# A change to a kernel

A Trainium2 kernel in raw Bass. Each change is traced through the code before it is run; then its result is given, and at the end why.

## The inputs

From the reference program:

~~~python
kernel_name = 'mk_sandwich_d1_jaxref_r4_4a7449'
_drawn_inputs = setup_inputs
def setup_inputs(seed: int=0):
    np.random.seed(seed)
    _w = jnp.asarray
    def _L0_attn_setup():
        import jax, jax.numpy as jnp
        import numpy as np
        import math
        HIDDEN = 512
        NUM_HEADS = 16
        HEAD_SIZE = HIDDEN // NUM_HEADS
        BATCH = 2
        SEQ = 512
        key = jax.random.key(seed)
        k_x, k_wq, k_bq, k_wo, k_bo = jax.random.split(key, 5)
        scale_in = 1.0 / math.sqrt(HIDDEN)
        return {'x': jax.random.normal(k_x, (BATCH, SEQ, HIDDEN), dtype=jnp.float32), 'Wqkv': jax.random.normal(k_wq, (HIDDEN, 3 * HIDDEN), dtype=jnp.float32) * scale_in, 'bqkv': jax.random.normal(k_bq, (3 * HIDDEN,), dtype=jnp.float32) * 0.01, 'Wo': jax.random.normal(k_wo, (HIDDEN, HIDDEN), dtype=jnp.float32) * scale_in, 'bo': jax.random.normal(k_bo, (HIDDEN,), dtype=jnp.float32) * 0.01}
    _L0_attn_in = _L0_attn_setup()
    def _L0_ffn_setup():
        import jax, jax.numpy as jnp
        import numpy as np
        ZERO_POINT = 128.0
        def _dequant(wq, scale):
            return (wq.astype(jnp.float32) - ZERO_POINT) * scale[:, None]
        key = jax.random.key(seed)
        ks = jax.random.split(key, 7)
        H, I = (512, 2048)
        B, S = (2, 512)
        hidden_state = jax.random.normal(ks[0], (B, S, H), dtype=jnp.float32)
        gate_w = jax.random.randint(ks[1], (I, H), 0, 64, dtype=jnp.int32)
        up_w = jax.random.randint(ks[2], (I, H), 0, 64, dtype=jnp.int32)
        down_w = jax.random.randint(ks[3], (H, I), 0, 64, dtype=jnp.int32)
        gate_scale = jax.random.uniform(ks[4], (I,), dtype=jnp.float32) * 0.02
        up_scale = jax.random.uniform(ks[5], (I,), dtype=jnp.float32) * 0.02
        down_scale = jax.random.uniform(ks[6], (H,), dtype=jnp.float32) * 0.02
        return {'hidden_state': hidden_state, 'gate_w': gate_w, 'gate_scale': gate_scale, 'up_w': up_w, 'up_scale': up_scale, 'down_w': down_w, 'down_scale': down_scale}
    _L0_ffn_in = _L0_ffn_setup()
    _d = {'L0_attn_x': _L0_attn_in['x'], 'L0_attn_Wqkv': _L0_attn_in['Wqkv'], 'L0_attn_bqkv': _L0_attn_in['bqkv'], 'L0_attn_Wo': _L0_attn_in['Wo'], 'L0_attn_bo': _L0_attn_in['bo'], 'L0_ffn_gate_w': _L0_ffn_in['gate_w'], 'L0_ffn_gate_scale': _L0_ffn_in['gate_scale'], 'L0_ffn_up_w': _L0_ffn_in['up_w'], 'L0_ffn_up_scale': _L0_ffn_in['up_scale'], 'L0_ffn_down_w': _L0_ffn_in['down_w'], 'L0_ffn_down_scale': _L0_ffn_in['down_scale']}
    _x0 = _d['L0_attn_x']
    _d['L0_attn_x'] = jax.random.normal(jax.random.fold_in(jax.random.key(seed), 1), (4, 1024, 512), dtype=_x0.dtype)
    del _x0
    return _d
def setup_inputs(seed=0):
    import zlib
    import numpy as np
    out = dict(_drawn_inputs(seed))
    spreads = {}
    factors = {}
    for name, (base, spread) in spreads.items():
        noise = np.random.default_rng([zlib.crc32(name.encode()), seed]).standard_normal(out[name].shape)
        drawn = base * np.exp(spread * noise) if base else spread * noise
        out[name] = jnp.asarray(drawn.astype(out[name].dtype))
    for name, factor in factors.items():
        out[name] = (out[name] * factor).astype(out[name].dtype)
    return out
~~~

## The kernel

This version passes the check below. Parts that the changes do not touch are left out, as marked.

~~~python
from contextlib import ExitStack
import concourse.bass as bass
from concourse import mybir
from concourse.alu_op_type import AluOpType as ALU
F32 = mybir.dt.float32
F32R = mybir.dt.float32r
F16 = mybir.dt.float16
BF16 = mybir.dt.bfloat16
I32 = mybir.dt.int32
ACT = mybir.ActivationFunctionType
AX = mybir.AxisListType
B, S, D = 4, 1024, 512
NH, HD = 16, 32
I = 2048
EPS = 1e-5
NG = 4 * B
XS = 1024.0
T = 4096.0
MROW = 32768.0
# ... lines 20 to 22 left out
class Queues:
# ... lines 24 to 29 left out
    def op(self, eng, fn, *waits):
        t = Tok(eng)
        for w in waits:
            if w is not None:
                w.used = True
        self.q[eng].append((fn, [w for w in waits if w is not None], t))
        return t
# ... lines 37 to 40 left out
    def dma(self, stream, out, in_, *waits):
        self.n[stream] += 16
        t = Tok(stream, self.n[stream])
        s = self.sem[stream]
        self.q["sp"].append((lambda e: e.dma_start(out, in_).then_inc(s, 16), [w for w in waits if w is not None], None))
        for w in waits:
            if w is not None:
                w.used = True
        return t
# ... lines 50 to 56 left out
    def run(self, eng, e):
        seen = {}
        for fn, waits, t in self.q[eng]:
            need = {}
            for w in waits:
# ... lines 62 to 69 left out
class Ring:
    def __init__(self, bufs):
        self.bufs, self.last, self.i = bufs, [()] * len(bufs), 0
    def take(self):
        k = self.i % len(self.bufs)
        self.i += 1
        return k, self.bufs[k], self.last[k]
    def free(self, k, *toks):
        self.last[k] = toks
def build(nc, x, wqkv, bqk, bqkv, wo, bo, wg, wu, gs, us, wd, ds, out):
    ctx = ExitStack()
    with ctx:
        Q = Queues(nc, ctx)
        op, dma = Q.op, Q.dma
        base = (nc.sbuf_base + 63) // 64 * 64
        end = nc.sbuf_usable_end
        class Map:
            def __init__(self, at):
                self.at = at
            def __call__(self, name, shape, dt):
# ... lines 90 to 94 left out
                assert self.at <= end, (name, self.at, end)
                return t
        fence = ctx.enter_context(nc.sbuf_tensor("fence", [128, (end - base) // 4 - 32], F32))
        A = Map(base)
        a0 = A.at
        W = [A(f"w{p}", [128, 4, 1536], F16) for p in "hl"]
        xT = [A(f"xT{p}", [128, 4, S], F16) for p in "hl"]
        stage = A("stage", [128, 2, 2, S], F16)
        V0 = A("v0", [128, 8, 512], F32)
        a1 = A.at
        V = [V0, A("v1", [128, 8, 512], F32)]
        a2 = A.at
        packs = [[A(f"{c}pack{i}", [128, 4, S], F16) for c in "qk"] for i in range(2)]
        Pt = A("pt", [128, 3, 4, 512], F32)
        tq = A("tq", [128, 2, 512], F32)
        a3 = A.at
        WO = [A(f"wo{p}", [128, 4, 512], F16) for p in "hl"]
        atT = [A(f"at{p}", [128, 4, S], F16) for p in "hl"]
# ... lines 113 to 123 stand in the diff
        ident = A("ident", [128, 128], F32)
        id16 = A("id16", [128, 128], F16)
        low = A("low", [128, 128], F16)
        upp = A("upp", [128, 128], F16)
        ones = A("ones", [128, 32], F32)
        onesb = A("onesb", [128, 128], BF16)
        mcol = A("mcol", [128, 2, 48], F32)
        mt = A("mt", [32, 128], F32)
        mt16 = A("mt16", [32, 2, 128], F16)
        bcol = A("bcol", [128, 8], F32)
        abcol = A("abcol", [128, 8], F32)
        nrm = A("nrm", [128, 64], F32)
        half = A("half", [128, 8], F32)
        st = A("st", [128, 3, 6], F32)
        mv = A("mv", [128, 6, 2], F32)
        rs = A("rs", [128, 6, 2], F32)
        gsc = A("gsc", [128, 16], F32)
        usc = A("usc", [128, 16], F32)
        raw = A("raw", [128, 2, 1024], I32)
        Bm = Map(a0)
        GU = Bm("gu", [128, 4, 2, I], F16)
        WD = Bm("wd", [128, 16, 512], F32R)
        assert Bm.at <= a1
        R0 = Map(a2)
        wraw = R0("wraw", [128, 4, 1536], F32)
        woraw = R0("woraw", [128, 4, 512], F32)
        braw = R0("braw", [128, 1536], F32)
# ... lines 151 to 157 stand in the diff
        hh = Bm("hh", [128, 4, 512], F32R)
        hl = Bm("hl", [128, 4, 512], F32R)
        ds_b = Bm("ds_b", [128, 512], F32)
        yy = Bm("yy", [128, 4, 512], F32)
# ... lines 162 to 168 stand in the diff
        NUM, DEN = ps[:, 6, :], ps[:, 7, :]
        s_w = [Q.stream(f"d_w{i}") for i in range(6)]
        s_raw = [Q.stream(f"d_raw{i}") for i in range(2)]
        s_x = [Q.stream(f"d_x{i}") for i in range(2)]
        s_xr = [Q.stream(f"d_xr{i}") for i in range(2)]
        s_p = [Q.stream(f"d_p{i}") for i in range(2)]
        s_m = [Q.stream(f"d_m{i}") for i in range(2)]
        s_o1 = [Q.stream(f"d_o1{i}") for i in range(2)]
        s_o2 = [Q.stream(f"d_o2{i}") for i in range(2)]
        s_i = [Q.stream(f"d_i{i}") for i in range(2)]
        s_out = [Q.stream(f"d_out{i}") for i in range(4)]
        s_st = {}
        c0 = op("pool", lambda e: e.memset(ident[:], 0.0))
        t_id = op("pool", lambda e: e.affine_select(out=ident[:], in_=ident[:], compare_op=ALU.not_equal, fill=1.0,
                                                    base=0, pattern=[[-1, 128]], channel_multiplier=1), c0)
        c1 = op("pool", lambda e: e.memset(id16[:], 0.0))
        t_i16 = op("pool", lambda e: e.affine_select(out=id16[:], in_=id16[:], compare_op=ALU.not_equal, fill=MROW,
# ... lines 186 to 193 left out
        t_onesb = op("pool", lambda e: e.memset(onesb[:], 1.0))
        op("pool", lambda e: e.memset(half[:, 0:6], -0.5))
        t_half = op("pool", lambda e: e.memset(half[:, 6:8], 0.5))
        xload = {}
        def load_x(t):
            k = t % 2
            xload[t] = dma(s_x[k], xin[:, k, :], xf[t * 128:(t + 1) * 128, :], *xin_free[k])
        xin_free = [(), ()]
# ... lines 202 to 215 stand in the diff
        def layernorm_stats(src, slot, scale, *waits):
            m = mv_i[0] % 6
            mv_i[0] += 1
            a = op("dve", lambda e: e.bn_stats(st[:, slot, :], src), *waits)
            b = op("dve", lambda e: e.bn_aggr(mv[:, m, :], st[:, slot, :]), a)
            c = op("pool", lambda e: e.tensor_scalar(rs[:, m, 0:1], mv[:, m, 1:2], EPS, scale ** -2, ALU.add, ALU.mult), b)
            d = op("pool", lambda e: e.tensor_tensor(rs[:, m, 1:2], rs[:, m, 0:1], half[:, 0:1], ALU.pow), c, t_half)
            return m, d
# ... lines 224 to 305 stand in the diff
        tq_free = [(), ()]
        tq_i = [0]
        def qk(n, m, j):
            b, g = divmod(n, 4)
            kb, bk, fr = banks.take()
            f = m * 512 + g * 128
            for i, (a, w) in enumerate(TERMS):
                for c in range(4):
                    mm = op("pe", lambda e, a=a, w=w, c=c, i=i: e.matmul(
                        bk, W[w][:, c, f:f + 128], xT[a][:, c, j * 512:(j + 1) * 512],
                        start=i == 0 and c == 0, stop=i == 2 and c == 3), t_W[m], xT_w[b * 8 + j * 4 + 3], *fr)
            s = tq_i[0] % 2
# ... lines 318 to 324 stand in the diff
            banks.free(kb, t)
            l = op("pool", lambda e: e.tensor_tensor(stage[:, m, 1, j * 512:(j + 1) * 512], tq[:, s, :], hi,
                                                     ALU.subtract), h, t)
            tq_free[s] = (l,)
            st_w[(n, m, j)] = l
            return mm
        pack_w = {}
        def load_packs(n, *free):
            i = n % 2
            for m, parts in ((0, (0, 0, 1)), (1, (0, 1, 0))):
                for h in range(4):
                    for r, p in enumerate(parts):
                        t = dma(s_p[i], packs[i][m][32 * r:32 * r + 32, h, :], stage[32 * h:32 * h + 32, m, p, :],
                                st_w[(n, m, 1)], *free)
            pack_w[n] = t
            stage_free[0] = (t,)
        v_w = {}
        v_free = [(), ()]
        def vproj(t):
            b, tt = divmod(t, 8)
            kb, bk, fr = banks.take()
            for i, (a, w) in enumerate(TERMS):
                for c in range(4):
                    mm = op("pe", lambda e, a=a, w=w, c=c, i=i: e.matmul(
                        bk, xT[a][:, c, tt * 128:(tt + 1) * 128], W[w][:, c, 1024:1536],
                        start=i == 0 and c == 0, stop=i == 2 and c == 3), t_W[2], xT_w[t], *fr)
            v = op("dve", lambda e: e.scalar_tensor_tensor(out=V[b % 2][:, tt, :], in0=bk, scalar=c_v, in1=bv_b[:],
                                                           op0=ALU.mult, op1=ALU.add), mm, t_c, *v_free[b % 2])
            banks.free(kb, v)
            v_w[t] = v
            return mm
# ... lines 356 to 359 left out
        def mjobs(n):
            lots = []
            for first in (0, 512):
                lots.append([(h, first // 128, first, 128) for h in range(4)])
                for h in (0, 2):
                    lots.append([(h, first // 128 + 1, first, 256), (h + 1, first // 128 + 1, first, 256)])
                for h in range(4):
                    lots.append([(h, first // 128 + 2, first, 384)])
                    lots.append([(h, first // 128 + 3, first, 512)])
            for h in range(4):
                for qb in range(4, 8):
                    lots.append([(h, qb, 0, 512)])
            return [lambda lot=lot: mjob(n, lot) for lot in lots]
        def mjob(n, lot):
            i = n % 2
            qp, kp = packs[i]
            kb, bk, fr = banks.take()
            at = 0
            for h, qb, k0, w in lot:
                diag = k0 + w == (qb + 1) * 128
                mm = op("pe", lambda e, h=h, qb=qb, k0=k0, w=w, at=at, diag=diag: e.matmul(
                    bk[:, at:at + w], qp[0:96, h, qb * 128:(qb + 1) * 128], kp[0:96, h, k0:k0 + w],
                    start=True, stop=not diag), pack_w[n], *fr)
                if diag:
                    mm = op("pe", lambda e, w=w, at=at: e.matmul(
# ... lines 385 to 388 left out
            col = h0 * 8 + qb if k0 == 0 else 32 + h0 * 4 + qb - 4
# ... lines 390 to 396 left out
        def mrows(n):
# ... lines 398 to 401 left out
            kb, bk, fr = banks.take()
            t = op("pe", lambda e: e.transpose(bk[0:32, 0:128], mcol[:, i, 0:32], ident[:]), c, *fr)
            mc_free[i] = (t,)
            f = op("dve", lambda e: e.tensor_scalar(mt[:], bk[0:32, 0:128], -1.0 / MROW, None, ALU.mult), t, *mt_free[0])
            banks.free(kb, f)
            g = op("dve", lambda e: e.tensor_copy(mt16[:, 0, :], mt[:]), f)
            l = op("dve", lambda e: e.tensor_tensor(mt16[:, 1, :], mt[:], mt16[:, 0, :], ALU.subtract), g)
            for p in range(2):
                d = dma(s_m[i], packs[i][0][96 + p:97 + p, :, :].rearrange("o h (q t) -> o (h q) t", q=8),
                        mt16[:, p, :], g, l)
            mt_free[0] = (d,)
            m_w[n] = d
        P = Ring([Pt[:, s, :, :] for s in range(3)])
        last_s = {}
        nd_free = [()]
        at_w = {}
        at_free = [()]
        def scores(n, j, kb):
            qp, kp = packs[n % 2]
            off = max(0, kb - 4 * j) * 128
            ks, pt, frp = P.take()
            ex = []
            for h in range(4):
                kk, bk, fr = banks.take()
                diag = kb >= 4 * j
                mm = op("pe", lambda e, h=h, bk=bk: e.matmul(
                    bk[:, off:512], kp[0:98, h, kb * 128:(kb + 1) * 128], qp[0:98, h, j * 512 + off:(j + 1) * 512],
                    start=True, stop=not diag), m_w[n], pack_w[n], t_k1[n % 2], *fr)
                if diag:
                    mm = op("pe", lambda e, bk=bk: e.matmul(bk[:, off:off + 128], upp[:], id16[:], start=False,
                                                           stop=True), t_upp)
                x = op("act", lambda e, h=h, bk=bk: e.activation(pt[:, h, off:512], bk[:, off:512], ACT.Exp, scale=esc),
                       mm, t_c, *frp)
                banks.free(kk, x)
                ex.append(x)
            last_s[n] = mm
            return n, j, kb, off, ks, pt, ex
        def weigh(step):
            n, j, kb, off, ks, pt, ex = step
            b, g = divmod(n, 4)
            first, last = kb == 0, kb == 4 * j + 3
            fr = nd_free[0] if first else ()
            for h in range(4):
                v = V[b % 2][:, kb, g * 128 + 32 * h:g * 128 + 32 * h + 32]
                op("pe", lambda e, h=h, v=v: e.matmul(NUM[32 * h:32 * h + 32, off:512], v, pt[:, h, off:512],
                                                      start=first, stop=last), ex[h], v_w[b * 8 + kb], *fr)
            for h in range(4):
                mm = op("pe", lambda e, h=h: e.matmul(DEN[32 * h:32 * h + 32, off:512], ones[:], pt[:, h, off:512],
                                                      start=first, stop=last), t_ones)
            P.free(ks, mm)
            if not last:
                return
# ... lines 454 to 468 stand in the diff
            at_w[(b, j)] = l_
            if g == 3 and j == 1:
                v_free[b % 2] = (mm,)
        atf_free = [()]
        xr_w = {}
# ... lines 474 to 481 stand in the diff
            xr_w[t] = dma(s_xr[k], xr[:, k, :], xf[t * 128:(t + 1) * 128, :], *xr_free[k])
        def woproj(t):
            b, tt = divmod(t, 8)
            k = t % 2
            if tt == 0:
                load_xr(t)
            if tt < 7:
                load_xr(t + 1)
            kb, bk, fr = banks.take()
            for i, (a, w) in enumerate(TERMS):
                for c in range(4):
                    mm = op("pe", lambda e, a=a, w=w, c=c, i=i: e.matmul(
                        bk, atT[a][:, c, tt * 128:(tt + 1) * 128], WO[w][:, c, :],
                        start=i == 0 and c == 0, stop=i == 2 and c == 3), t_W[3], at_w[(b, tt // 4)], *fr)
            if tt == 7:
                at_free[0] = (mm,)
# ... lines 498 to 504 stand in the diff
            xr_free[k] = (a,)
            store[t, 1] = dma(s_o1[k], x1d[t * 128:(t + 1) * 128, :], x1[:, k, :], a)
            xr2[t] = layernorm_stats(x1[:, k, :], 2, XS, a)
# ... lines 508 to 531 stand in the diff
        t_wd = [None]
        def load_ffn(which, c, free):
            k = raw_i[0] % 2
            raw_i[0] += 1
            if which < 4:
                m, half_ = divmod(which, 2)
                src = (wg, wu)[m][c * 128:(c + 1) * 128, half_ * 1024:(half_ + 1) * 1024]
                dst = GU[:, c, m, half_ * 1024:(half_ + 1) * 1024]
                ra = raw[:, k, :]
            else:
                src = wd.rearrange("(c p) n -> p c n", p=128)[:, 2 * c:2 * c + 2, :]
                dst = WD[:, 2 * c:2 * c + 2, :]
                ra = raw[:, k, :].rearrange("p (c n) -> p c n", c=2)
            d = dma(s_raw[k], ra, src, *raw_free[k])
            t = op("pool" if which % 2 else "dve",
                   lambda e: e.tensor_scalar(dst, ra, -128.0, 1.0, ALU.add, ALU.mult), d, *free)
            raw_free[k] = (t,)
            if which < 4:
# ... lines 550 to 589 stand in the diff
                    plans.append(spread([lambda t=t: vj(t) for t in range(8 * b + 8, 8 * b + 16)], [0, 1, 2, 4, 6, 8, 10]))
            if n == NG - 2:
                jobs = [lambda w=w, c=c: load_ffn(w, c, (lastread[0],)) for c in range(4) for w in range(4)]
                plans.append(spread(jobs, list(range(0, 12))))
            if n == NG - 1:
                jobs = [lambda c=c: load_ffn(4 + c % 2, c, (lastread[0], v_free[0][0], stage_free[0][0])) for c in range(8)]
                plans.append(spread(jobs, list(range(0, 12))))
# ... lines 597 to 604 stand in the diff
                if pend is not None:
                    weigh(pend)
                pend = cur
            if n + 1 < NG:
                mrows(n + 1)
            if n + 2 < NG:
                for m in range(2):
                    for j in range(2):
                        lastread[0] = qk(n + 2, m, j)
                load_packs(n + 2, last_s[n])
        weigh(pend)
        tail = pend[6] + [P.last[pend[4]][0], last_s[NG - 1]]
        in_w = {}
# ... lines 618 to 626 stand in the diff
        s_ds = Q.stream("d_ds")
# ... lines 628 to 642 stand in the diff
        yy_free = [()] * 4
        hw = {}
        def gate_up(n):
            Tt, i = divmod(n, 16)
            k = Tt % 2
            bks = []
            for m in range(2):
                kb, bk, fr = gub.take()
# ... lines 651 to 657 stand in the diff
            if i == 15:
                in_free[k] = (mm,)
            (kg, bg, mg), (ku, bu, mu) = bks
            s = n % 2
            a = op("act", lambda e: e.activation(sg[:, s, :], bg, ACT.Silu, scale=gsx[:, i:i + 1]), mg, t_gs,
                   *sg_free[s])
            gub.free(kg, a)
            h = op("dve", lambda e: e.scalar_tensor_tensor(out=hf[:, s, :], in0=bu, scalar=usx[:, i:i + 1],
                                                           in1=sg[:, s, :], op0=ALU.mult, op1=ALU.mult),
                   mu, a, t_us, *hf_free[s])
            gub.free(ku, h)
            sg_free[s] = (h,)
            q = n % 4
            u = op("act", lambda e: e.activation(hh[:, q, :], hf[:, s, :], ACT.Copy), h, *h_free[q])
            l = op("dve", lambda e: e.tensor_tensor(hl[:, q, :], hf[:, s, :], hh[:, q, :].bitcast(F32),
                                                    ALU.subtract), u)
            hf_free[s] = (l,)
            hw[n] = l
        t_us = op("dve", lambda e: e.tensor_scalar(usc[:], usc[:], 1.0 / XS, None, ALU.mult), d_b)
        t_gs = op("dve", lambda e: e.tensor_scalar(gsc[:], gsc[:], 1.0 / XS, None, ALU.mult), d_b)
        gsx, usx = gsc, usc
        def down(n):
            Tt, i = divmod(n, 16)
            q = n % 4
            for s in range(4):
# ... lines 683 to 689 stand in the diff
                    finish(Tt, s, mm)
                    later.append(lambda s=s: finish2(Tt, s))
            h_free[q] = (mm,)
# ... lines 693 to 699 stand in the diff
        def finish2(Tt, s):
            k = Tt % 2
            m, r = layernorm_stats(yy[:, s, :], 0, 1.0, yw[s])
            z = op("dve", lambda e: e.tensor_scalar(yy[:, s, :], yy[:, s, :], mv[:, m, 0:1], rs[:, m, 1:2],
                                                    ALU.subtract, ALU.mult), r)
            a = op("dve", lambda e: e.tensor_tensor(yy[:, s, :], yy[:, s, :], x1in[:, k, s, :], ALU.add), z, in_w[Tt])
            in_free[k] = in_free[k] + (a,)
            t = Tt * 4 + s
            yy_free[s] = (dma(s_out[s], of[t * 128:(t + 1) * 128, :], yy[:, s, :], a),)
            if s == 3 and Tt + 2 < 8:
# ... lines 710 to 715 stand in the diff
            if later and n % 2 or n > 128:
                later.pop(0)()
            while n > 128 and later:
                later.pop(0)()
        Q.q["sp"].append((lambda e: None, [yy_free[s][0] for s in range(4)] + [store[30, 1], store[31, 1], store[30, 2], store[31, 2]], None))
        Q.count()
        block = ctx.enter_context(nc.Block())
        @block.tensor
        def _(e):
            Q.run("pe", e)
        @block.scalar
        def _(e):
            Q.run("act", e)
        @block.vector
        def _(e):
            Q.run("dve", e)
        @block.gpsimd
        def _(e):
            Q.run("pool", e)
        @block.sync
        def _(e):
# ... lines 737 to 764 left out
~~~

## The check

Each version is built for the chip and then run in the instruction-level simulator with its race detector on. The run must end, and the outputs must be finite and agree with the reference within bounds. A version can fail by a data race, a semaphore race, a deadlock, NaN or inf, wrong values, a read of memory that it has not written, or a refusal by the build. The simulator fills memory that was never written with NaN and refuses most reads of bytes that still belong to an earlier tile.

## Change 1, to the kernel above

~~~diff
--- before.py
+++ after.py
@@ -113,11 +113,10 @@
         atf = A("atf", [128, 512], F32)
         rec = A("rec", [128, 512], F32)
         xin = A("xin", [128, 2, 512], F32)
-        xn = A("xn", [128, 512], F32)
+        xn = A("xn", [128, 2, 512], F32)
         xr = A("xr", [128, 2, 512], F32)
         yt = A("yt", [128, 512], F32)
         x1 = A("x1", [128, 2, 512], F32)
-        xn2 = A("xn2", [128, 512], F32)
         x2s = A("x2s", [128, 2, 2, 4, 128], F16)
         bo_b = A("bo_b", [128, 512], F32)
         bv_b = A("bv_b", [128, 512], F32)
@@ -151,7 +150,7 @@
         R1 = Map(a1)
         sq = R1("sq", [128, 4, 2048], BF16)
         Bm = Map(a1)
-        x2in = Bm("x2in", [128, 2, 2, 4, 512], F16)
+        x2in = Bm("x2in", [128, 2, 4, 2, 4, 128], F16)
         x1in = Bm("x1in", [128, 2, 4, 512], F32)
         sg = Bm("sg", [128, 2, 512], F32)
         hf = Bm("hf", [128, 2, 512], F32)
@@ -162,7 +161,7 @@
         assert Bm.at <= a3, (Bm.at, a3)
         ps = ctx.enter_context(nc.psum_tensor("ps", [128, 8, 512], F32))
         x1d = nc.dram_tensor("x1d", (B * S, D), F32, kind="Internal").ap()
-        x2d = nc.dram_tensor("x2d", (2, 4, 128, B * S), F16, kind="Internal").ap()
+        x2d = nc.dram_tensor("x2d", (B * S // 128, 128, 1024), F16, kind="Internal").ap()
         xf = x.rearrange("b s d -> (b s) d")
         of = out.rearrange("b s d -> (b s) d")
         banks = Ring([ps[:, i, :] for i in range(6)])
@@ -202,14 +201,15 @@
         load_x(0)
         load_x(1)
         wv = wqkv.rearrange("(c p) n -> p c n", p=128)
-        d_w = [dma(s_w[c], wraw[:, c, :], wv[:, c, :]) for c in range(4)]
+        d_w = [dma(s_w[m], wraw[:, :, m * 512:(m + 1) * 512], wv[:, :, m * 512:(m + 1) * 512]) for m in range(2)]
         dma(s_w[4], braw[:], bqkv.partition_broadcast(128))
-        dma(s_w[4], bcol[:], bqk)
-        dma(s_w[4], bo_b[:], bo.partition_broadcast(128))
-        dma(s_w[4], gsc[:], gs)
-        dma(s_w[4], usc[:], us)
-        d_b = dma(s_w[4], bv_b[:], bqkv[1024:1536].partition_broadcast(128))
-        d_wo = dma(s_w[5], woraw[:], wo.rearrange("(c p) n -> p c n", p=128))
+        d_b0 = dma(s_w[4], bcol[:], bqk)
+        d_w.append(dma(s_w[2], wraw[:, :, 1024:1536], wv[:, :, 1024:1536]))
+        d_w.append(dma(s_w[3], woraw[:], wo.rearrange("(c p) n -> p c n", p=128)))
+        dma(s_w[5], bo_b[:], bo.partition_broadcast(128))
+        dma(s_w[5], gsc[:], gs)
+        dma(s_w[5], usc[:], us)
+        d_b = dma(s_w[5], bv_b[:], bqkv[1024:1536].partition_broadcast(128))
         xstat = {}
         st_free = [None] * 3
         mv_i = [0]
@@ -224,82 +224,117 @@
         t_W = {}
         xT_w = {}
         xT_r = []
-        xn_free = [()]
-        def ln1(t):
-            k, col = t % 2, (t % 8) * 128
-            m, r = layernorm_stats(xin[:, k, :], 0, XS, xload[t])
-            a = op("dve", lambda e: e.tensor_scalar(xn[:], xin[:, k, :], mv[:, m, 0:1], rs[:, m, 1:2],
-                                                    ALU.subtract, ALU.mult), r, *xn_free[0])
-            xin_free[k] = (a,)
+        xn_free = [(), ()]
+        ln = {}
+        xn_i = [0]
+        def ln1_stats(t):
+            ln[t] = layernorm_stats(xin[:, t % 2, :], 0, XS, xload[t])
+        def normed(src, stat, *waits):
+            m, r = stat
+            k = xn_i[0] % 2
+            xn_i[0] += 1
+            return k, op("dve", lambda e: e.tensor_scalar(xn[:, k, :], src, mv[:, m, 0:1], rs[:, m, 1:2],
+                                                          ALU.subtract, ALU.mult), r, *xn_free[k], *waits)
+        def turned(k, a):
+            kb, bk, fr = banks.take()
+            for c in range(4):
+                mm = op("pe", lambda e, c=c: e.transpose(bk[:, c * 128:(c + 1) * 128], xn[:, k, c * 128:(c + 1) * 128],
+                                                        ident[:]), a, t_id, *fr)
+            xn_free[k] = (mm,)
+            return kb, bk.rearrange("p (c n) -> p c n", c=4), mm
+        def ln1_norm(t):
+            k, a = normed(xin[:, t % 2, :], ln[t])
+            xin_free[t % 2] = (a,)
             if t + 2 < 32:
                 load_x(t + 2)
-            kb, bk, fr = banks.take()
-            for c in range(4):
-                mm = op("pe", lambda e, c=c: e.transpose(bk[:, c * 128:(c + 1) * 128], xn[:, c * 128:(c + 1) * 128],
-                                                        ident[:]), a, t_id, *fr)
-            xn_free[0] = (mm,)
-            src = bk.rearrange("p (c n) -> p c n", c=4)
+            ln[t] = k, a
+        def ln1_turn(t):
+            col = (t % 8) * 128
+            kb, src, mm = turned(*ln[t])
             h = op("act", lambda e: e.activation(xT[0][:, :, col:col + 128], src, ACT.Copy), mm, *xT_r)
             l = op("dve", lambda e: e.tensor_tensor(xT[1][:, :, col:col + 128], src, xT[0][:, :, col:col + 128],
                                                     ALU.subtract), h)
             banks.free(kb, l)
             xT_w[t] = l
-        for t in range(3):
-            ln1(t)
-        t_sq = []
-        for c in range(4):
-            t_sq.append(op("act", lambda e, c=c: e.activation(sq[:, c, 0:1536], wraw[:, c, :], ACT.Square), d_w[c]))
-        t_sqo = op("act", lambda e: e.activation(sq[:, :, 1536:2048], woraw[:], ACT.Square), d_wo)
-        t_mx = []
-        for m in range(4):
+        def staged(stages, items):
+            n = len(stages)
+            def at(i):
+                for s in reversed(range(n)):
+                    if 0 <= i - s < len(items):
+                        stages[s](items[i - s])
+            return [lambda i=i: at(i) for i in range(len(items) + n - 1)]
+        LN1 = (ln1_stats, ln1_norm, ln1_turn)
+        first_ln = staged(LN1, list(range(8)))
+        for job in first_ln[:4]:
+            job()
+        N_ = lambda a, b: nrm[:, a:b]
+        rawof = lambda m: wraw[:, :, m * 512:(m + 1) * 512] if m < 3 else woraw[:]
+        t_b2 = op("act", lambda e: e.activation(braw[:], braw[:], ACT.Square), d_b0)
+        t_bm = op("dve", lambda e: e.tensor_reduce(N_(4, 7), braw[:].rearrange("p (m n) -> p m n", m=3), AX.X, ALU.max),
+                  t_b2)
+        t_om = {}
+        t_inv = {}
+        def column_norms(m):
+            t_sq = op("act", lambda e: e.activation(sq[:, :, m * 512:(m + 1) * 512], rawof(m), ACT.Square), d_w[m])
             k, bk, fr = banks.take()
             for c in range(4):
-                mm = op("pe", lambda e, c=c, m=m, bk=bk: e.matmul(bk, onesb[:], sq[:, c, m * 512:(m + 1) * 512],
-                                                                 start=c == 0, stop=c == 3),
-                        t_sq[c], t_sqo if m == 3 else None, t_onesb, *fr)
-            t_mx.append(op("dve", lambda e, m=m, bk=bk: e.reduce_max(nrm[:, m:m + 1], bk, AX.X), mm))
-            banks.free(k, t_mx[-1])
-        t_b2 = op("act", lambda e: e.activation(braw[:], braw[:], ACT.Square), d_b)
-        t_bm = op("dve", lambda e: e.tensor_reduce(nrm[:, 4:7], braw[:].rearrange("p (m n) -> p m n", m=3), AX.X, ALU.max), t_b2)
-        N_ = lambda a, b: nrm[:, a:b]
-        p1 = op("pool", lambda e: e.tensor_scalar(N_(8, 12), N_(0, 4), 1e-30, 2.0 ** -26, ALU.max, ALU.mult), t_mx[3])
-        p2 = op("pool", lambda e: e.tensor_tensor(N_(12, 16), N_(8, 12), half[:, 0:4], ALU.pow), p1, t_half)
-        p3 = op("pool", lambda e: e.tensor_scalar(N_(22, 25), N_(0, 3), float(D), None, ALU.mult), t_mx[3])
-        p4 = op("pool", lambda e: e.tensor_tensor(N_(16, 19), N_(22, 25), N_(4, 7), ALU.add), p3, t_bm)
-        p5 = op("pool", lambda e: e.tensor_scalar(N_(25, 27), N_(16, 18), 2.0 / T ** 2, 2.0 ** -16, ALU.mult, ALU.max), p4)
-        p6 = op("pool", lambda e: e.tensor_scalar(N_(27, 28), N_(18, 19), 2.0 / 2.0 ** 26, 1e-30, ALU.mult, ALU.max), p4)
-        p7 = op("pool", lambda e: e.tensor_tensor(N_(19, 22), N_(25, 28), half[:, 0:3], ALU.pow), p5, p6)
-        v1 = op("dve", lambda e: e.reciprocal(N_(28, 32), N_(12, 16)), p2)
-        v2 = op("dve", lambda e: e.reciprocal(N_(40, 43), N_(19, 22)), p7)
-        v3 = op("dve", lambda e: e.scalar_tensor_tensor(out=N_(32, 34), in0=N_(28, 30), scalar=1.0 / XS, in1=N_(19, 21),
-                                                        op0=ALU.mult, op1=ALU.mult), v1, v2)
-        v4 = op("dve", lambda e: e.tensor_scalar(N_(34, 35), N_(30, 31), 1.0 / XS, None, ALU.mult), v1)
-        v5 = op("dve", lambda e: e.tensor_tensor(N_(35, 36), N_(31, 32), N_(42, 43), ALU.mult), v1, v2)
-        v6 = op("dve", lambda e: e.scalar_tensor_tensor(out=N_(36, 37), in0=N_(40, 41), scalar=float(HD) ** -0.5,
-                                                        in1=N_(41, 42), op0=ALU.mult, op1=ALU.mult), v2)
-        op("dve", lambda e: e.tensor_scalar(abcol[:, 0:4], bcol[:, 0:4], N_(19, 20), None, ALU.mult), d_b, p7)
-        t_c = op("dve", lambda e: e.tensor_scalar(abcol[:, 4:8], bcol[:, 4:8], N_(20, 21), None, ALU.mult), d_b, p7)
+                mm = op("pe", lambda e, c=c: e.matmul(bk, onesb[:], sq[:, c, m * 512:(m + 1) * 512],
+                                                      start=c == 0, stop=c == 3), t_sq, t_onesb, *fr)
+            mx = op("dve", lambda e: e.reduce_max(N_(m, m + 1), bk, AX.X), mm)
+            banks.free(k, mx)
+            p1 = op("pool", lambda e: e.tensor_scalar(N_(8 + m, 9 + m), N_(m, m + 1), 1e-30, 2.0 ** -26,
+                                                      ALU.max, ALU.mult), mx)
+            t_om[m] = op("pool", lambda e: e.tensor_tensor(N_(12 + m, 13 + m), N_(8 + m, 9 + m), half[:, 0:1], ALU.pow),
+                         p1, t_half)
+            t_inv[m] = op("dve", lambda e: e.reciprocal(N_(28 + m, 29 + m), N_(12 + m, 13 + m)), t_om[m])
+            if m == 3:
+                return
+            p3 = op("pool", lambda e: e.tensor_scalar(N_(22 + m, 23 + m), N_(m, m + 1), float(D), None, ALU.mult), mx)
+            p4 = op("pool", lambda e: e.tensor_tensor(N_(16 + m, 17 + m), N_(22 + m, 23 + m), N_(4 + m, 5 + m),
+                                                      ALU.add), p3, t_bm)
+            sc_, lo_ = (2.0 / T ** 2, 2.0 ** -16) if m < 2 else (2.0 / 2.0 ** 26, 1e-30)
+            p5 = op("pool", lambda e: e.tensor_scalar(N_(25 + m, 26 + m), N_(16 + m, 17 + m), sc_, lo_,
+                                                      ALU.mult, ALU.max), p4)
+            p7 = op("pool", lambda e: e.tensor_tensor(N_(19 + m, 20 + m), N_(25 + m, 26 + m), half[:, 0:1], ALU.pow), p5)
+            t_al[m] = p7
+            t_ial[m] = op("dve", lambda e: e.reciprocal(N_(40 + m, 41 + m), N_(19 + m, 20 + m)), p7)
+        t_al = {}
+        t_ial = {}
+        t_q = {}
+        def qk_scale(m):
+            op("dve", lambda e: e.scalar_tensor_tensor(out=N_(32 + m, 33 + m), in0=N_(28 + m, 29 + m), scalar=1.0 / XS,
+                                                       in1=N_(19 + m, 20 + m), op0=ALU.mult, op1=ALU.mult),
+               t_inv[m], t_al[m])
+            t_q[m] = op("dve", lambda e: e.tensor_scalar(abcol[:, 4 * m:4 * m + 4], bcol[:, 4 * m:4 * m + 4],
+                                                         N_(19 + m, 20 + m), None, ALU.mult), d_b0, t_al[m])
+        def vo_scale():
+            op("dve", lambda e: e.scalar_tensor_tensor(out=N_(36, 37), in0=N_(40, 41), scalar=float(HD) ** -0.5,
+                                                       in1=N_(41, 42), op0=ALU.mult, op1=ALU.mult), t_ial[0], t_ial[1])
+            op("dve", lambda e: e.tensor_scalar(N_(34, 35), N_(30, 31), 1.0 / XS, None, ALU.mult), t_inv[2])
+            return op("dve", lambda e: e.tensor_tensor(N_(35, 36), N_(31, 32), N_(42, 43), ALU.mult), t_inv[3], t_ial[2])
         c_v, c_o, esc, beta = N_(34, 35), N_(35, 36), N_(36, 37), N_(21, 22)
         def split(m):
             src = wraw[:, :, m * 512:(m + 1) * 512] if m < 3 else woraw[:]
             dst = [w[:, :, m * 512:(m + 1) * 512] if m < 3 else w[:] for w in (W if m < 3 else WO)]
             om = N_(12 + m, 13 + m)
             for c in range(4):
-                a = op("act", lambda e, c=c: e.activation(dst[0][:, c, :], src[:, c, :], ACT.Copy, scale=om), p2)
+                a = op("act", lambda e, c=c: e.activation(dst[0][:, c, :], src[:, c, :], ACT.Copy, scale=om), t_om[m])
                 t_W[m] = op("dve", lambda e, c=c: e.scalar_tensor_tensor(out=dst[1][:, c, :], in0=src[:, c, :], scalar=om,
                                                                         in1=dst[0][:, c, :], op0=ALU.mult,
                                                                         op1=ALU.subtract), a)
             return t_W[m]
+        column_norms(0)
+        first_ln[4]()
+        column_norms(1)
+        first_ln[5]()
+        qk_scale(0)
         split(0)
-        ln1(3)
-        ln1(4)
+        first_ln[6]()
+        first_ln[7]()
+        qk_scale(1)
         split(1)
-        ln1(5)
-        ln1(6)
-        ln1(7)
-        split(2)
-        prep = split(3)
-        t_k1 = [op("dve", lambda e, i=i: e.memset(packs[i][1][96:98, :, :], MROW), prep) for i in range(2)]
+        first_ln[8]()
+        first_ln[9]()
         TERMS = ((0, 0), (1, 0), (0, 1))
         stage_free = [()]
         st_w = {}
@@ -318,7 +353,7 @@
             tq_i[0] += 1
             hi = stage[:, m, 0, j * 512:(j + 1) * 512]
             h = op("act", lambda e: e.activation(hi, bk, ACT.Identity, scale=N_(32 + m, 33 + m),
-                                                 bias=abcol[:, 4 * m + g:4 * m + g + 1]), mm, t_c, *stage_free[0])
+                                                 bias=abcol[:, 4 * m + g:4 * m + g + 1]), mm, t_q[m], *stage_free[0])
             t = op("dve", lambda e: e.tensor_scalar(tq[:, s, :], bk, N_(32 + m, 33 + m),
                                                     abcol[:, 4 * m + g:4 * m + g + 1], ALU.mult, ALU.add),
                    mm, h, *tq_free[s])
@@ -454,15 +489,19 @@
             dn = op("act", lambda e: e.activation(rec[:], DEN, ACT.Copy), mm, *atf_free[0])
             nm = op("dve", lambda e: e.tensor_scalar(atf[:], NUM, beta, None, ALU.mult), mm, *atf_free[0])
             nd_free[0] = (nm, dn)
-            late_jobs.append(lambda: normalise(n, j, mm, dn, nm))
+            late_jobs.extend([lambda c=c: invert(c, dn) for c in range(4)])
+            late_jobs.append(lambda: normalise(n, j, mm, nm))
             if n == NG - 1 and j == 1:
-                late_jobs.pop()()
+                while late_jobs:
+                    late_jobs.pop(0)()
         late_jobs = []
-        def normalise(n, j, mm, dn, nm):
+        def invert(c, dn):
+            late_w[0] = op("dve", lambda e: e.reciprocal(rec[:, c * 128:c * 128 + 128], rec[:, c * 128:c * 128 + 128]), dn)
+        late_w = [None]
+        def normalise(n, j, mm, nm):
             b, g = divmod(n, 4)
             cols = slice(j * 512, (j + 1) * 512)
-            r = op("dve", lambda e: e.reciprocal(rec[:], rec[:]), dn)
-            a = op("dve", lambda e: e.tensor_tensor(atf[:], atf[:], rec[:], ALU.mult), nm, r)
+            a = op("dve", lambda e: e.tensor_tensor(atf[:], atf[:], rec[:], ALU.mult), nm, late_w[0])
             h_ = op("pool", lambda e: e.tensor_copy(atT[0][:, g, cols], atf[:]), a, *at_free[0])
             l_ = op("pool", lambda e: e.tensor_tensor(atT[1][:, g, cols], atf[:], atT[0][:, g, cols], ALU.subtract), h_)
             atf_free[0] = (l_,)
@@ -474,8 +513,6 @@
         xr_free = [(), ()]
         x1_free = [(), ()]
         x2_free = [(), ()]
-        yt_free = [()]
-        xn2_free = [()]
         store = {}
         def load_xr(t):
             k = t % 2
@@ -498,7 +535,11 @@
             y = op("dve", lambda e: e.scalar_tensor_tensor(out=yt[:], in0=bk, scalar=c_o, in1=bo_b[:], op0=ALU.mult,
                                                            op1=ALU.add), mm, t_c)
             banks.free(kb, y)
-            m, r = layernorm_stats(yt[:], 1, 1.0, y)
+            st1[t] = layernorm_stats(yt[:], 1, 1.0, y)
+        st1 = {}
+        def residual(t):
+            k = t % 2
+            m, r = st1[t]
             z = op("dve", lambda e: e.tensor_scalar(x1[:, k, :], yt[:], mv[:, m, 0:1], rs[:, m, 1:2], ALU.subtract,
                                                     ALU.mult), r, *x1_free[k])
             a = op("dve", lambda e: e.tensor_tensor(x1[:, k, :], x1[:, k, :], xr[:, k, :], ALU.add), z, xr_w[t])
@@ -508,24 +549,15 @@
         xr2 = {}
         def turn2(t):
             k = t % 2
-            m, r = xr2[t]
-            a = op("dve", lambda e: e.tensor_scalar(xn2[:], x1[:, k, :], mv[:, m, 0:1], rs[:, m, 1:2], ALU.subtract,
-                                                    ALU.mult), r, *xn2_free[0])
+            kx, a = normed(x1[:, k, :], xr2[t])
             x1_free[k] = (a, store[t, 1])
-            kb, bk, fr = banks.take()
-            for c in range(4):
-                mm = op("pe", lambda e, c=c: e.transpose(bk[:, c * 128:(c + 1) * 128], xn2[:, c * 128:(c + 1) * 128],
-                                                        ident[:]), a, *fr)
-            xn2_free[0] = (mm,)
-            src = bk.rearrange("p (c n) -> p c n", c=4)
+            kb, src, mm = turned(kx, a)
             h = op("act", lambda e: e.activation(x2s[:, k, 0, :, :], src, ACT.Copy), mm, *x2_free[k])
             l = op("dve", lambda e: e.tensor_tensor(x2s[:, k, 1, :, :], src, x2s[:, k, 0, :, :], ALU.subtract), h)
             banks.free(kb, l)
-            for p in range(2):
-                d = dma(s_o2[k], x2d[p, :, :, t * 128:(t + 1) * 128].rearrange("c p n -> p c n"), x2s[:, k, p, :, :],
-                        h, l)
-            x2_free[k] = (d,)
-            store[t, 2] = d
+            store[t, 2] = dma(s_o2[k], x2d[t], x2s[:, k, :, :, :].rearrange("p a c n -> p (a c n)"), h, l)
+            x2_free[k] = (store[t, 2],)
+        WOJ = (woproj, residual, turn2)
         raw_i = [0]
         raw_free = [(), ()]
         t_gu = {}
@@ -550,40 +582,43 @@
                 t_gu[which, c] = t
             else:
                 t_wd.append(t)
-        for n in range(2):
-            for m in range(2):
-                for j in range(2):
-                    last = qk(n, m, j)
-            if n == 0:
-                load_packs(0, prep)
-                for t in range(8):
-                    last = vproj(t)
-            else:
-                load_packs(1, prep)
-        for job in mjobs(0):
+        lastread = [None]
+        for m, j in ((0, 0), (0, 1), (1, 0), (1, 1)):
+            qk(0, m, j)
+        column_norms(2)
+        column_norms(3)
+        t_c = vo_scale()
+        split(2)
+        prep = split(3)
+        t_k1 = [op("dve", lambda e, i=i: e.memset(packs[i][1][96:98, :, :], MROW), prep) for i in range(2)]
+        load_packs(0, prep)
+        for t in range(4):
+            vproj(t)
+        for m, j in ((0, 0), (0, 1), (1, 0), (1, 1)):
+            qk(1, m, j)
+        load_packs(1, prep)
+        for i, job in enumerate(mjobs(0)):
             job()
+            if i % 8 == 7:
+                lastread[0] = vproj(4 + i // 8)
         mrows(0)
-        xT_r[:] = []
         def spread(jobs, slots):
             out_ = {s: [] for s in range(12)}
             for i, jb in enumerate(jobs):
                 out_[slots[i * len(slots) // len(jobs)]].append(jb)
             return out_
         pend = None
-        lastread = [None]
         for n in range(NG):
             b, g = divmod(n, 4)
             plans = []
             if g == 0 and b > 0:
-                wos = [lambda t=t: woproj(t) for t in range(8 * b - 8, 8 * b)]
-                plans.append(spread([lambda t=t: turn2(t) for t in range(8 * b - 8, 8 * b)], list(range(1, 5))))
-                plans.append(spread(wos, list(range(0, 4))))
+                plans.append(spread(staged(WOJ, list(range(8 * b - 8, 8 * b))), [0, 0, 1, 1, 2, 2, 3, 3, 4, 5]))
             if n + 1 < NG:
                 plans.append(spread(mjobs(n + 1), list(range(3, 12))))
             if b + 1 < B:
                 if g == 2:
                     xT_r[:] = [lastread[0]]
-                    plans.append(spread([lambda t=t: ln1(t) for t in range(8 * b + 8, 8 * b + 16)], list(range(0, 8))))
+                    plans.append(spread(staged(LN1, list(range(8 * b + 8, 8 * b + 16))), list(range(0, 10))))
                 if g == 3:
                     def vj(t):
                         lastread[0] = vproj(t)
@@ -597,8 +632,9 @@
             steps = [(0, kb) for kb in range(4)] + [(1, kb) for kb in range(8)]
             for s, (j, kb) in enumerate(steps):
                 cur = scores(n, j, kb)
-                if late_jobs:
-                    late_jobs.pop()()
+                for _ in range(2 if len(late_jobs) == 5 else 1):
+                    if late_jobs:
+                        late_jobs.pop(0)()
                 for plan in plans:
                     for jb in plan[s]:
                         jb()
@@ -618,9 +654,9 @@
         in_free = [(), ()]
         def load_in(Tt, *w):
             k = Tt % 2
-            for p in range(2):
-                dma(s_i[k], x2in[:, k, p, :, :], x2d[p, :, :, Tt * 512:(Tt + 1) * 512].rearrange("c p n -> p c n"),
-                    *[store[t, 2] for t in range(4 * Tt, 4 * Tt + 4)], *in_free[k], *w)
+            if True:
+                dma(s_i[k], x2in[:, k, :, :, :, :].rearrange("p s a c n -> p s (a c n)"),
+                    x2d[4 * Tt:4 * Tt + 4].rearrange("s p f -> p s f"), *[store[t, 2] for t in range(4 * Tt, 4 * Tt + 4)], *in_free[k], *w)
             in_w[Tt] = dma(s_i[k], x1in[:, k, :, :],
                            x1d[Tt * 512:(Tt + 1) * 512, :].rearrange("(s p) n -> p s n", p=128),
                            *[store[t, 1] for t in range(4 * Tt, 4 * Tt + 4)])
@@ -628,15 +664,13 @@
         load_in(0, *tail)
         load_in(1, *tail)
         d_ds = dma(s_ds, ds_b[:], ds.partition_broadcast(128), *tail)
-        for t in range(24, 32):
-            woproj(t)
-            if t > 24:
-                turn2(t - 1)
-        turn2(31)
-        gub = Ring([ps[:, i, :] for i in range(4, 8)])
+        gub = Ring([ps[:, i, :] for i in range(4)])
         for i in range(4):
-            gub.free(i, *(banks.last[4 + i] if i < 2 else nd_free[0]))
-        acc_free = [banks.last[i] for i in range(4)]
+            gub.free(i, *banks.last[i])
+        ACC = [ps[:, i, :] for i in range(4, 8)]
+        acc_free = [banks.last[4], banks.last[5], nd_free[0], nd_free[0]]
+        banks = gub
+        tail_jobs = staged(WOJ, list(range(24, 32)))
         h_free = [()] * 4
         sg_free = [(), ()]
         hf_free = [(), ()]
@@ -651,7 +685,7 @@
                 for p in range(2):
                     for c in range(4):
                         mm = op("pe", lambda e, m=m, p=p, c=c, bk=bk: e.matmul(
-                            bk, GU[:, c, m, i * 128:(i + 1) * 128], x2in[:, k, p, c, :],
+                            bk, GU[:, c, m, i * 128:(i + 1) * 128], x2in[:, k, :, p, c, :],
                             start=p == 0 and c == 0, stop=p == 1 and c == 3),
                             in_w[Tt], *[t_gu[w, c] for w in (2 * m, 2 * m + 1)], *fr)
                 bks.append((kb, bk, mm))
@@ -683,7 +717,7 @@
                 for p in range(2):
                     src = (hh, hl)[p]
                     mm = op("pe", lambda e, s=s, src=src, p=p: e.matmul(
-                        ps[:, s, :], src[:, q, s * 128:(s + 1) * 128], WD[:, i, :],
+                        ACC[s], src[:, q, s * 128:(s + 1) * 128], WD[:, i, :],
                         start=i == 0 and p == 0, stop=i == 15 and p == 1), hw[n], *t_wd[1:],
                         *(acc_free[s] if i == 0 else ()))
                 if i == 15:
@@ -693,7 +727,7 @@
         fin_free = [()]
         later = []
         def finish(Tt, s, mm):
-            y = op("dve", lambda e: e.tensor_tensor(yy[:, s, :], ps[:, s, :], ds_b[:], ALU.mult), mm, d_ds, *yy_free[s])
+            y = op("dve", lambda e: e.tensor_tensor(yy[:, s, :], ACC[s], ds_b[:], ALU.mult), mm, d_ds, *yy_free[s])
             acc_free[s] = (y,)
             yw[s] = y
         yw = {}
@@ -710,6 +744,11 @@
                 load_in(Tt + 2)
         for n in range(128 + 2):
             if n < 128:
+                if n == 0:
+                    for job in tail_jobs[:4]:
+                        job()
+                elif n < 7:
+                    tail_jobs[3 + n]()
                 gate_up(n)
             if n >= 2:
                 down(n - 2)
~~~

### Trace

1. The hunks, in order.
- Allocations: `xn` gets two slots and `xn2` goes. `x2in` becomes [128,2,4,2,4,128], with the same bytes. `x2d` becomes (32,128,1024).
- Loads: `wraw` is loaded per matrix on s_w[0..2], and `woraw` on s_w[3]. s_w[4] carries `braw` and `bcol` (`d_b0`). s_w[5] carries `bo_b`, `gsc`, `usc` and `bv_b` (`d_b`).
- LN1 is split into three stages, with `normed` and `turned` shared.
- Norms: `column_norms`, `qk_scale` and `vo_scale` replace one block. `t_c` now comes from `vo_scale`.
- `qk` waits `t_q[m]`.
- The reciprocal becomes four `invert` jobs and then `normalise`, popped one or two per slot.
- woproj, residual and turn2 become staged jobs. `turn2` stores one DMA into `x2d[t]`.
- The prologue is reordered, and vproj(4..7) sit among mjobs(0).
- The slot plans change for WOJ and LN1.
- `load_in` uses one x2 DMA. `gub` takes banks 0..3 and `ACC` takes banks 4..7. Tail jobs run among gate_up(0..6).

2. Is `xn` reused too early? Trip i of `staged` runs stage 2 of item i-2, stage 1 of i-1 and stage 0 of i. Norm(i-1) uses the slot of norm(i-3), and turn(i-3) set `xn_free` on trip i-1. LN1 runs at g == 2 and WOJ at g == 0 or in the tail, so the shared counter `xn_i` never mixes the two users with one pending. Closed by `*xn_free[k]`.

3. Does `xload` exist for every stats call? Loads 0 and 1 are made first. Trip 1 runs norm(0), which loads 2, before stats(1). Trip 2 loads 3 before stats(2). Stats(8) in the later group finds the load made by norm(6). This holds.

4. Scales. `p1` waits `mx`, `t_om[m]` waits `p1`, and `t_inv[m]` waits `t_om[m]`. `p4` waits `p3` and `t_bm`. `t_b2` waits `d_b0`, which is 32 on s_w[4], that stream's whole count, so `braw` and `bcol` have landed. `t_q[m]` waits `d_b0` and `t_al[m]`. `vo_scale` waits `t_ial[0]`, `t_ial[1]`, `t_inv[2]`, `t_inv[3]` and `t_ial[2]`. All of these are sound.

5. Who now waits for s_w[5]? The old code had `t_b2 = op("act", ..., d_b)` and `t_c = op("dve", ..., d_b, p7)`. Both waits are gone or moved to `d_b0`. The new `t_c` is `op("dve", ..., t_inv[3], t_ial[2])`, and none of its ancestors is `d_b`. The printed waits on `d_b` that remain are those of `t_us` and `t_gs`, queued on DVE after all sixteen attention groups.

6. The read: in vproj, `scalar_tensor_tensor(out=V[b % 2][:, tt, :], in0=bk, scalar=c_v, in1=bv_b[:], ...)` waits `mm, t_c, *v_free[b % 2]`. For t = 0, `mm` waits `t_W[2]`, `xT_w[0]` and a bank token. `t_W[2]` leads to `d_w[2]` on s_w[2], and `xT_w[0]` leads to s_x[0]. No branch reaches s_w[5] = 64.

7. Could later SP loads order it? DVE has waited on x loads 2..7, issued after the `bv_b` DMA. The Trainium skill's page on DMA says that completion is not FIFO per issuing engine, and that only the DMA's own full semaphore count says the data has landed. So the write of `bv_b` and the DVE read of it are unordered. `bo_b` in woproj has the same gap, since that op also waits only `mm, t_c`. The order of the issues on SP does not close this.

8. Prologue overlays. `sq` takes 4*2048*2 = 16384 bytes, exactly V1. `wraw`, `woraw` and `braw` take 24+8+6 = 38 KiB from a2. `tq` starts at 32+24 = 56 KiB, so qk(0) before split(3) does not touch the raw weights. `load_packs(0, prep)` and `t_k1` wait `prep`. `braw` lies under Pt slot 0, and the scores matmul waits `t_k1`, a DVE op later than `t_bm`. This closes.

9. mjobs count: 1+2+8 = 11 lots per `first`, so 22, plus 16, is 38. i = 7, 15, 23, 31 give vproj(4..7), and no vproj(8).

10. Late jobs. Weigh of the last step of group n runs at the end of slot 0 of n+1 and adds five jobs. Slot 1 pops two (invert 0 and 1), slot 2 invert 2, slot 3 invert 3, slot 4 `normalise`. At n = 4 the WOJ slots [0,0,1,1,2,2,3,3,4,5] put woproj(4), (5) in slot 2 and (6), (7) in slot 3. Is `at_w[(0, 1)]` current by then? It is set only inside `normalise`, so it still holds the token of n = 2, g == 2. Woproj(4..7) therefore read `atT[..][:, 3, 512:1024]` before normalise(3, 1) writes it. Moreover woproj(7) sets `at_free[0]`, on which `h_` waits, so that write is forced behind the reads. For b = 0 those bytes were never written. This is a second, certain fault: a read of unwritten NaN-filled memory. It comes after the whole of batch 0's attention work.

11. The residual stages. `yt` is one slot, but residual(i-1) is queued on DVE before woproj(i) writes it, and its `a` already waits on `z`, the op that reads `yt`. `x1` waits `x1_free[k]`, set by turn2 one trip earlier. `xr_free` is set before load_xr(t + 1). `x2d[t]` and `x2in` share the (a c n) order, so the moving operand `x2in[:, k, :, p, c, :]` gives 4*128 = 512 columns for a 512-column bank. The Trainium skill does not say whether a split free shape must match the output's. Its element counts agree.

12. Tail. `gub` takes over the last tokens of banks 0..3, and `acc_free` holds those of 4, 5 and `nd_free[0]` for 6 and 7. `banks = gub` rebinds the closure's name before the tail jobs run. Ten jobs: four at n = 0, then indices 4..9 at n = 1..6. Load_in(6), which needs store[24..27, 2], is called only after Tt = 4 finishes. WO, atT, yt, x1 and xr lie past a3, clear of `Bm`. This closes.

13. Weighing. Two faults stand. The `bv_b` read has lost its waits on `d_b`; it holds on every schedule as a missing order, and it is met at vproj(0), early in the run. The atT read at woproj(4) is certain too, but comes four attention groups later and would show as an unwritten read or NaN. With the race detector on, the unordered DMA write against the DVE read of `bv_b` should be reported first. The likeliest alternative is G, should the detector miss that pair.

Verdict before the run: it fails with a data race (chance of passing: 3 in 100).

### Result

The version read memory that it had not written, or went out of bounds.

~~~text
RuntimeError: Attempt to read data for sbuf tensor ath_64 (id: 22) accessed memory that's uninitialized
~~~

## Trying a fix

Step 10 found this fault: `ath_64` is `atT[0]`, and `woproj(4)` traced in slot 2 reads columns that `normalise(3, 1)` writes in slot 4. Job 4 must sit in slot 4 or later. The lost `d_b` order of steps 5 to 7 is restored through `t_c`, covering `bv_b` and `bo_b`.

~~~diff
--- before.py
+++ after.py
@@ -312,5 +312,6 @@
                                                        in1=N_(41, 42), op0=ALU.mult, op1=ALU.mult), t_ial[0], t_ial[1])
             op("dve", lambda e: e.tensor_scalar(N_(34, 35), N_(30, 31), 1.0 / XS, None, ALU.mult), t_inv[2])
-            return op("dve", lambda e: e.tensor_tensor(N_(35, 36), N_(31, 32), N_(42, 43), ALU.mult), t_inv[3], t_ial[2])
+            return op("dve", lambda e: e.tensor_tensor(N_(35, 36), N_(31, 32), N_(42, 43), ALU.mult), t_inv[3], t_ial[2],
+                      d_b)
         c_v, c_o, esc, beta = N_(34, 35), N_(35, 36), N_(36, 37), N_(21, 22)
         def split(m):
@@ -613,5 +614,5 @@
             plans = []
             if g == 0 and b > 0:
-                plans.append(spread(staged(WOJ, list(range(8 * b - 8, 8 * b))), [0, 0, 1, 1, 2, 2, 3, 3, 4, 5]))
+                plans.append(spread(staged(WOJ, list(range(8 * b - 8, 8 * b))), [0, 0, 1, 1, 4, 4, 5, 5, 6, 7]))
             if n + 1 < NG:
                 plans.append(spread(mjobs(n + 1), list(range(3, 12))))
~~~

In slot 4 the late job `normalise` is traced before the plans, so `woproj(4)` takes the new `at_w` token. `woproj(7)` falls in slot 5, before `normalise` of the next batch's j = 0 in slot 8, so `at_free` still guards the overwrite. `d_b` waits for nothing, so the added wait makes no cycle. The remaining risk is a later fault in the tail, such as the split free shape of `x2in`, that the first stop hid. Chance of passing: 86 in 100.

The patched version passed the check.

The run confirms that the failing read is gone; it was not run on a chip. The new slots cure the fault while keeping the four `invert` jobs and the staged stages, but jobs 4 to 9 start two slots later. The try says "The lost `d_b` order"; later x loads, awaited in full, likely carried that order already, so that wait is likely redundant. No run tested either hunk alone.

## Why change 1 failed

The deciding rule comes from the code: a wait takes the token that exists when it is recorded. Before the change, one late job, popped in slot 1 of the next group, set `at_w[(0, 1)]` ahead of `woproj(4)` in slot 2. A chip would be harmed: `h_` waits on `woproj(7)`, so the reads always come first, over unwritten bytes and, for later batches, over the previous batch's.

The trace in hindsight. Step 10 found the cause, with correct slots. Step 13 ranked it below the `bv_b` claim of step 7, and that ranking was wrong. Step 7 took "completion is not FIFO per issuing engine" as the whole rule. The Trainium skill's DMA page also says that an engine's semaphore increment lands only after every earlier write from that SDMA engine; its warning concerns a later DMA on fewer engines.

Here the `bv_b` load and the x loads each have a slowest dimension of 128, so likely 16 engines each. `load_x(2)` is issued on SP after `bv_b`, and DVE waits for its full count in `layernorm_stats` before the first `vproj`. That orders `bv_b`, and `bo_b` too. The printed shapes and order of calls showed this, so "holds on every schedule as a missing order" was unfounded. The failing version's run named the `atT` read and no race. The patched version adds a wait on `d_b`, so its pass says nothing about whether that wait was needed.

To carry over. When a deferred job is cut into pieces popped over several slots, recompute the slot of its last piece and compare it with every consumer that looks up its token. Before calling a dropped DMA wait a race, check whether a later DMA on the same queue, using at least all the engines of the first, is already awaited in full.
